# A change to a kernel

A Trainium2 kernel in Tile. Each change is traced through the code before it is run; then its result is given, and at the end why.

## The inputs

From the reference program:

~~~python
kernel_name = 'mk_flamingo_gated_d2_seqx_r4_202b23'
~~~

The reference program's inputs, by name, type and shape:

~~~text
x: float32 [16, 256, 256]
ctx_1024: float32 [16, 77, 256]
fside_BxSxS2_0: float32 [16, 256, 77]
mask_BxSxS2_ik1: int32 [16, 256, 77]
g_xattn: float32 [2]
g_ffn: float32 [2]
L0_xattn_ln1_g: float32 [256]
L0_xattn_ln1_b: float32 [256]
L0_xattn_ln2_g: float32 [256]
L0_xattn_ln2_b: float32 [256]
L0_xattn_Wq: float32 [256, 1024]
L0_xattn_Wkv: float32 [256, 2048]
L0_xattn_Wo: float32 [1024, 256]
L0_ffn_router_w: float32 [8, 256]
L0_ffn_expert_weights: float32 [8, 256, 256]
L1_xattn_wq_k: float32 [256, 256]
L1_xattn_wq_b: float32 [256]
L1_xattn_wk_k: float32 [256, 256]
L1_xattn_wk_b: float32 [256]
L1_xattn_wv_k: float32 [256, 256]
L1_xattn_wv_b: float32 [256]
L1_xattn_wo_k: float32 [256, 256]
L1_xattn_wo_b: float32 [256]
L1_ffn_Wq: float32 [256, 512]
L1_ffn_Wk: float32 [256, 512]
L1_ffn_Wv: float32 [256, 512]
L1_ffn_Wqa: float32 [256, 64]
L1_ffn_Wqb: float32 [64, 512]
L1_ffn_Wka: float32 [256, 64]
L1_ffn_Wkb: float32 [64, 512]
L1_ffn_Wg1a: float32 [256, 16]
L1_ffn_Wg1b: float32 [16, 512]
L1_ffn_bg1: float32 [512]
L1_ffn_Wg2a: float32 [256, 16]
L1_ffn_Wg2b: float32 [16, 512]
L1_ffn_bg2: float32 [512]
L1_ffn_We: float32 [256, 4]
L1_ffn_Wga: float32 [256, 64]
L1_ffn_Wgb: float32 [64, 512]
L1_ffn_norm_w: float32 [64]
L1_ffn_Wo: float32 [512, 256]
~~~

## The kernel

This version passes the check below. Parts that the changes do not touch are left out, as marked.

~~~python
from contextlib import ExitStack
import numpy as np
import concourse.bass as bass
import concourse.tile as tile
from concourse import mybir
from concourse._compat import with_exitstack
from concourse.masks import make_identity
F32 = mybir.dt.float32
I32 = mybir.dt.int32
AF = mybir.ActivationFunctionType
ALU = mybir.AluOpType
AX = mybir.AxisListType
PSUM = bass.MemoryType.PSUM
P = 128
B, S, D = 16, 256, 256
S2 = 77
EPS = 1e-5
V_LN1G, V_LN1B, V_LN2G, V_LN2B, V_QB, V_KB, V_NW, V_ONE, V_GATE, V_N = 0, 2, 4, 6, 8, 10, 12, 13, 14, 18
def bc(ap, shape, *axes):
    for a in axes:
        ap = ap.unsqueeze(a)
    return ap.to_broadcast(list(shape))
E_MOST, R_MOST = 1e30, 1e25
# ... lines 24 to 34 stand in the diff
    with tc.tile_pool(name="flag", bufs=1) as fp:
        check = {n: fp.tile(shape, F32, tag=n, name=n) for n, shape in (
            ("esum", [P, 2 * S]), ("rsum", [P, S]), ("most", [P, 2 * B]), ("uneven", [P, B]),
            ("gates", [P, 2 * B]), ("second", [P, 4]), ("logs", [P, 2 * B]),
            ("rows", [P, 2, 8]), ("rsum2", [P, 2 * B]), ("rsum0", [P, 8 * B]))}
        for x in check.values():
            nc.gpsimd.memset(x, 0.0)
        bad = check["bad"] = fp.tile([1, 1], I32, tag="bad", name="bad")
        layers(tc, t, out, check)
        with tc.If(nc.values_load(bad[0:1, 0:1], min_val=0, max_val=P,
                                  skip_runtime_bounds_check_because="a count of partitions") > 0):
            layers(tc, t, out, None)
@with_exitstack
def layers(ctx: ExitStack, tc: tile.TileContext, t, out, check):
    nc = tc.nc
    fast = check is not None
    cp = ctx.enter_context(tc.tile_pool(name="const", bufs=1))
    st = ctx.enter_context(tc.tile_pool(name="stats", bufs=4))
    io = ctx.enter_context(tc.tile_pool(name="io", bufs=3))
    def const(name, shape, dtype=F32):
        return cp.tile(list(shape), dtype, tag=name, name=name)
    xs, cs = [None] * B, [None] * B
    def load_x(b):
        xs[b] = const(f"x{b}", [P, 2, D])
# ... lines 59 to 62 left out
    def load_w(name, rows, cols, pool=cp):
        w = pool.tile([P, rows // P, cols], F32, tag=name, name=name)
        src = t[name].rearrange("(k p) f -> p k f", p=P)
# ... lines 66 to 69 left out
    s0, s12, s1 = (ctx.enter_context(ExitStack()) for _ in range(3))
    w0 = s0.enter_context(tc.tile_pool(name="s0w", bufs=1))
    w12 = s12.enter_context(tc.tile_pool(name="s12w", bufs=1, side="right"))
    ws1 = s1.enter_context(tc.tile_pool(name="s1w", bufs=1, side="right"))
# ... lines 74 to 81 left out
    vec = const("vec", [P, V_N])
# ... lines 83 to 95 left out
    prio = const("prio", [P, 8])
    nc.sync.dma_start(out=prio, in_=t["prio"])
    wq2, wk2, wv2, wo2 = (load_w(n, D, D, w12) for n in ("wq2", "wk2", "wv2", "wo2"))
    if fast:
        both, own, pmask = (w12.tile(shape, F32, tag=n, name=n) for n, shape in (
            ("both", [P, 2, D]), ("own", [P, 2, 32]), ("pmask", [P, 2])))
        before, offs = (ws1.tile(shape, F32, tag=n, name=n) for n, shape in (
            ("before", [P, P]), ("offs", [P, 2, 2, 8])))
        gbo = const("gbo", [P, D])
        for n, x in (("both", both), ("own", own), ("pmask", pmask), ("before", before),
# ... lines 106 to 113 left out
    make_identity(nc, ident)
    nhalf = const("nhalf", [P, 16])
    nc.gpsimd.memset(nhalf, -0.5)
    ones = const("ones", [P, P])
    nc.gpsimd.memset(ones, 1.0)
    gate = const("gate", [P, 4])
# ... lines 120 to 138 stand in the diff
        rs = st.tile([P, 2, 2], F32, tag="rs", name="rs")
        bst = st.tile([P, 2, 6], F32, tag="bst", name="bst")
        for i in range(n):
            dve.bn_stats(bst[:p, i, :], src[:, i, :])
        for i in range(n):
            dve.bn_aggr(mv[:p, i, :], bst[:p, i, :])
        pool.tensor_scalar(rs[:p, 0, :n], mv[:p, :n, 1], 1.0, EPS, ALU.mult, ALU.add)
        pool.tensor_tensor(rs[:p, 0, :n], rs[:p, 0, :n], nhalf[:p, :n], ALU.pow)
        return mv, rs
    def normed(dst, src, mv, rs, p=P, n=2):
        dve.scalar_tensor_tensor(rs[:p, 1, :n], mv[:p, :n, 0], -1.0, rs[:p, 0, :n], ALU.mult, ALU.mult)
        for i in range(n):
            act.activation(dst[:, i, :], src[:, i, :], AF.Identity, bias=rs[:p, 1, i:i + 1],
                           scale=rs[:p, 0, i:i + 1])
# ... lines 153 to 177 stand in the diff
        with ExitStack() as sx:
            w1 = sx.enter_context(tc.tile_pool(name="s0w1", bufs=1, reuse_waits="tile"))
            w2 = sx.enter_context(tc.tile_pool(name="s0w2", bufs=2, reuse_waits="tile"))
            w3 = sx.enter_context(tc.tile_pool(name="s0w3", bufs=3, reuse_waits="tile"))
            psc = sx.enter_context(tc.tile_pool(name="s0psc", bufs=2, space=PSUM, reuse_waits="tile"))
            pss = sx.enter_context(tc.tile_pool(name="s0ps", bufs=4, space=PSUM, reuse_waits="tile"))
            def bank(name):
                return pss.tile([P, 512], F32, tag="ps", name=name)
            xn, cn, kvT, v, o = {}, {}, {}, {}, {}
            def norms(b):
                y = w1.tile([P, 2, D], F32, tag="y", name="y")
                xn[b] = w2.tile([P, 2, D], F32, tag="xn", name="xn")
                cn[b] = w2.tile([S2, 1, D], F32, tag="cn", name="cn")
                layernorm(y, xs[b], P, 2)
                layernorm(xn[b], y, P, 2)
                layernorm(cn[b], cs[b].unsqueeze(1), S2, 1)
            def keys_values(b):
                kvT[b] = w2.tile([P, 2, NK], F32, tag="kvT", name="kvT")
                for k in range(2):
                    ps = bank("tr")
                    for i in range(2):
                        nc.tensor.transpose(ps[:, i * P:(i + 1) * P], xn[b][:, i, k * P:(k + 1) * P], ident)
# ... lines 200 to 217 left out
            def scores(b, m, i):
# ... lines 219 to 239 left out
                den = st.tile([P, 2], F32, tag="den", name="den")
# ... lines 241 to 244 left out
            def values(b, m, i, p, den):
# ... lines 246 to 248 left out
                for j in range(2):
# ... lines 250 to 252 left out
                    src = ps[:KC, :3 * P].rearrange("p (c q) -> p c q", c=3)
# ... lines 254 to 268 left out
                    oT = w2.tile([P, 8, P], F32, tag="oT", name="oT")
# ... lines 270 to 301 left out
        def __init__(self):
            self.pos = w12.tile([P, B, 2, 2, 2], I32, tag="pos", name="pos")
            self.rows = [tc.dram_tile([8 * ALL_ROWS, D], F32, name=f"rows{n}") for n in range(2)]
            self.out = [tc.dram_tile([8 * ROWS, D], F32, name=f"rows_out{n}") for n in range(2)]
            self.xn, self.xnT, self.mv, self.ps, self.e, self.hs, self.xw = ({} for _ in range(7))
            self.m2, self.add = {}, {}
            self.gathers = [(b, i, k) for p in range(0, B, 2) for k in range(2) for b in (p, p + 1) for i in range(2)]
# ... lines 309 to 390 left out
            at = st.tile([P, 2, 2, 2, 8], F32, tag="at", name="at")
# ... lines 392 to 415 left out
        route = Route()
# ... lines 417 to 427 left out
    def stage0_fast(bank):
        with ExitStack() as sx:
            w1 = sx.enter_context(tc.tile_pool(name="f0w1", bufs=1, reuse_waits="tile"))
            w2 = sx.enter_context(tc.tile_pool(name="f0w2", bufs=2, reuse_waits="tile"))
            psc = sx.enter_context(tc.tile_pool(name="f0psc", bufs=2, space=PSUM, reuse_waits="tile"))
# ... lines 433 to 445 left out
                xn[b] = w1.tile([P, 2, D], F32, tag="xn", name="xn")
# ... lines 447 to 512 left out
                    oT[b] = w1.tile([P, 8, S], F32, tag="oT", name="oT")
# ... lines 514 to 524 left out
                    rd = w2.tile([P, S], F32, tag="rd", name="rd")
# ... lines 526 to 547 left out
            def run(steps, b, g):
                for f, d, *a in steps.get(g, ()):
                    if 0 <= b + d < B:
                        f(b + d, *a)
# ... lines 552 to 605 left out
    if fast:
        s_banks = ctx.enter_context(ExitStack())
        pss = s_banks.enter_context(tc.tile_pool(name="f012ps", bufs=4, space=PSUM, reuse_waits="tile"))
        def shared_bank(name):
            return pss.tile([P, 512], F32, tag="ps", name=name)
# ... lines 611 to 614 left out
    w3 = ctx.enter_context(tc.tile_pool(name="s3w", bufs=1, reuse_waits="tile"))
    def c3(name, shape):
        return w3.tile(list(shape), F32, tag=name, name=name)
    weights = []
    def w3_load(name, shape, src=None):
        x = c3(name, shape)
        src = t[src or name]
# ... lines 622 to 628 left out
    wo3 = w3_load("wo3", [P, 4, D])
    dmask = w3_load("dmask", [P, 2, P if fast else 320], "smask" if fast else "dmask")
    amask = w3_load("amask", [P, 384])
    def load_weights(n):
        for x, src in weights[:n]:
# ... lines 634 to 638 left out
        xnT = pool.tile([P, 2, S], F32, tag="xnT", name="xnT")
        ps = bank("tr")
# ... lines 641 to 645 left out
    def stage1():
        with ExitStack() as sx:
            w2 = sx.enter_context(tc.tile_pool(name="s1w2", bufs=2, reuse_waits="tile"))
            w3_ = sx.enter_context(tc.tile_pool(name="s1w3", bufs=3, reuse_waits="tile"))
            pss = sx.enter_context(tc.tile_pool(name="s1ps", bufs=8, space=PSUM, reuse_waits="tile"))
            def bank(name):
                return pss.tile([P, 512], F32, tag="ps", name=name)
            def route(b):
                xn = w2.tile([P, 2, D], F32, tag="xn", name="xn")
# ... lines 655 to 676 left out
                add = st.tile([P, 2], F32, tag="add", name="add")
# ... lines 678 to 701 left out
    def stage2():
        with ExitStack() as sx:
            w2 = sx.enter_context(tc.tile_pool(name="s2w2", bufs=2, reuse_waits="tile"))
            w3_ = sx.enter_context(tc.tile_pool(name="s2w3", bufs=3, reuse_waits="tile"))
            psc = sx.enter_context(tc.tile_pool(name="s2psc", bufs=2, space=PSUM, reuse_waits="tile"))
            pss = sx.enter_context(tc.tile_pool(name="s2ps", bufs=4, space=PSUM, reuse_waits="tile"))
            def bank(name):
                return pss.tile([P, 512], F32, tag="ps", name=name)
# ... lines 710 to 716 left out
                xn = w2.tile([P, 2, D], F32, tag="xn", name="xn")
# ... lines 718 to 759 left out
                mx = st.tile([P, 16], F32, tag="mx", name="mx")
# ... lines 761 to 763 left out
                den = st.tile([P, 16], F32, tag="den", name="den")
# ... lines 765 to 791 left out
                oT = w2.tile([P, 2, P], F32, tag="oT", name="oT")
# ... lines 793 to 811 left out
    def stage1_fast(keep, prep, bank):
        with ExitStack() as sx:
            w1 = sx.enter_context(tc.tile_pool(name="f1w1", bufs=1, reuse_waits="tile"))
            w2 = sx.enter_context(tc.tile_pool(name="f1w2", bufs=2, reuse_waits="tile"))
            w3_ = sx.enter_context(tc.tile_pool(name="f1w3", bufs=3, reuse_waits="tile"))
            w4 = sx.enter_context(tc.tile_pool(name="f1w4", bufs=4, reuse_waits="tile"))
            psx = sx.enter_context(tc.tile_pool(name="f1ps", bufs=4, space=PSUM, reuse_waits="tile"))
            def own_bank(name):
                return psx.tile([P, 512], F32, tag="ps", name=name)
# ... lines 821 to 940 left out
    class Prepare:
        def __init__(self, keep, keep2, bank):
            self.pool, self.bank, self.mv, self.xn, self.xnT, self.qT = keep2, bank, {}, {}, {}, {}
            self.vd = [keep.tile([S2, 2, D], F32, tag=f"vd{n}", name=f"vd{n}") for n in range(3)]
            for x in self.vd:
                pool.memset(x, 0.0)
            self.qb = keep.tile([P, 2], F32, tag="qb", name="qb")
            dve.tensor_scalar(self.qb, vec[:, V_QB:V_QB + 2], 0.25, None, ALU.mult)
        def stats(self, b):
            self.mv[b] = moments(xs[b])
        def norm(self, b):
            self.xn[b] = self.pool.tile([P, 2, D], F32, tag="xn", name="xn")
            normed(self.xn[b], xs[b], *self.mv.pop(b))
# ... lines 954 to 958 left out
        def turn(self, b):
            x, ps = self.xn.pop(b), self.bank("tr")
            xnT = self.xnT[b] = self.pool.tile([P, 2, S], F32, tag="xnT", name="xnT")
# ... lines 962 to 964 left out
            act.copy(xnT, ps.rearrange("p (k s) -> p k s", k=2))
        def queries(self, b):
            xnT, ps = self.xnT.pop(b), self.bank("q")
            qT = self.qT[b] = self.pool.tile([P, 2, S], F32, tag="qT", name="qT")
            for c in range(2):
                for k in range(2):
                    pe.matmul(ps[:, c * S:(c + 1) * S], wq2[:, k, c * P:(c + 1) * P], xnT[:, k, :],
# ... lines 972 to 983 stand in the diff
                gps[b] = w3_.tile([S2, S], F32, tag="gp", name="gp")
                nc.sync.dma_start(out=gps[b], in_=t["gpT"][b])
            def scores(b, c):
                neg, kd, _ = ctx_side[b]
                qT = prep.qT[b]
                sc = psc.tile([P, 4, 2, S], F32, tag="sc", name="sc")
# ... lines 990 to 994 left out
                act.activation(e, sc[:S2], AF.Exp, bias=neg, accum_out=most[:S2, 2 * b + c:2 * b + c + 1])
                if c == 0:
                    gpx[b] = bank("gpx")
                    act.copy(gpx[b][:S2, :S], gps.pop(b))
            def weigh(b, c, lo, hi):
# ... lines 1000 to 1002 left out
                dve.tensor_tensor(pgs[b, c][:, lo:hi], e[:, lo:hi], bc(gp, [S2, hi - lo, 2, S], 1, 1), ALU.mult)
            def values(b, c):
                if c == 0:
                    oT[b] = w2.tile([P, 2, S], F32, tag="oT", name="oT")
# ... lines 1007 to 1014 left out
                rd = w2.tile([P, S], F32, tag="rd", name="rd")
                act.activation(rd, ps[:, S:], AF.Ln)
                act.activation(rd, rd, AF.Exp, scale=-1.0, accum_out=rsum[:, 2 * b + c:2 * b + c + 1])
                ods[b, c] = ps, rd
            def outputs(b, c):
                ps, rd = ods.pop((b, c))
                x = w2.tile([P, S], F32, tag="dr", name="dr")
                dve.tensor_tensor(x, ps[:, S:], rd, ALU.mult)
                dve.scalar_tensor_tensor(rd, x, 2.0, rd, ALU.subtract, ALU.mult)
                dve.scalar_tensor_tensor(oT[b][:, c, :], ps[:, :S], -1.0, rd, ALU.mult, ALU.mult)
            def project(b):
                ps, x = bank("proj"), oT.pop(b)
                for c in range(2):
                    for i in range(2):
                        pe.matmul(ps[:, i * D:(i + 1) * D], x[:, c, i * P:(i + 1) * P], wo2[:, c, :],
                                  start=c + i == 0, stop=c + i == 2)
                dve.scalar_tensor_tensor(xs[b], ps.rearrange("p (i d) -> p i d", i=2), gate[:, 2:3], xs[b],
                                         ALU.mult, ALU.add)
            def run(f, b, *a):
                if 0 <= b < B:
# ... lines 1035 to 1058 stand in the diff
                    load_weights(1)
            assert not weights and not route.gathers
    def stage3():
        with ExitStack() as sx:
            w1 = sx.enter_context(tc.tile_pool(name="s3w1", bufs=1, reuse_waits="tile"))
            w2 = sx.enter_context(tc.tile_pool(name="s3w2", bufs=2, reuse_waits="tile"))
            pss = sx.enter_context(tc.tile_pool(name="s3ps", bufs=8, space=PSUM, reuse_waits="tile"))
            def bank(name):
                return pss.tile([P, 512], F32, tag="ps", name=name)
            def tokens(i):
                return slice(i * P, (i + 1) * P)
            def prepare(b):
                xn = w2.tile([P, 2, D], F32, tag="xn", name="xn")
                layernorm(xn, xs[b], P, 2)
                xnT = normed_T(w2, bank, xn)
                low = w2.tile([P, 2, S], F32, tag="low", name="low")
                for c in range(2):
                    ps = bank("low")
                    for k in range(2):
                        nc.tensor.matmul(ps[:, :S], la[:, k, c * P:(c + 1) * P], xnT[:, k, :],
                                         start=k == 0, stop=k == 1)
                    if c == 0:
                        nc.vector.tensor_copy(low[:, c, :], ps[:, :S])
# ... lines 1082 to 1090 left out
                _, hot = first_max("e", e, shape)
# ... lines 1092 to 1097 left out
                hT = w2.tile([4, 2, S], F32, tag="hT", name="hT")
                nc.vector.tensor_copy(hT, ps[:4, :].rearrange("p (w s) -> p w s", w=2))
                same = bank("same")
# ... lines 1101 to 1103 left out
                same = same[:, :S].rearrange("p (i s) -> p i s", i=2)
                em = w2.tile([P, 2, 320], F32, tag="em", name="em")
# ... lines 1106 to 1110 left out
                am = w2.tile([P, 384], F32, tag="am", name="am")
# ... lines 1112 to 1115 left out
                gw = w2.tile([P, 2, 512], F32, tag="gw", name="gw")
                for i in range(2):
# ... lines 1118 to 1125 left out
                    mx = st.tile([P, 8], F32, tag="kmx", name="kmx")
# ... lines 1127 to 1129 left out
                    den = st.tile([P, 8], F32, tag="kden", name="kden")
# ... lines 1131 to 1133 left out
                    zs = []
                    lg = w1.tile([P, 3, 512], F32, tag="lg", name="lg")
# ... lines 1136 to 1162 left out
                ee = w2.tile([P, 2, 320], F32, tag="ee", name="ee")
# ... lines 1164 to 1182 left out
            def products(n, qg, kk, hx, am):
                at = w2.tile([P, 2, 384], F32, tag=f"at{n}", name=f"at{n}")
# ... lines 1185 to 1205 left out
            def finish(b, gw, o):
                ss = st.tile([P, 2, 8], F32, tag="ss", name="ss")
                sq = w1.tile([P, 2, 512], F32, tag="sq", name="sq")
# ... lines 1209 to 1216 left out
                for i in range(2):
# ... lines 1218 to 1220 left out
                    oT = w2.tile([P, 4, P], F32, tag="oT", name="oT")
# ... lines 1222 to 1224 left out
                    for m in range(4):
                        nc.tensor.matmul(ps[:, :D], oT[:, m, :], wo3[:, m, :], start=m == 0, stop=m == 3)
                    nc.vector.scalar_tensor_tensor(xs[b][:, i, :], ps[:, :D], gate[:, 3:4], xs[b][:, i, :],
                                                   ALU.mult, ALU.add)
                nc.sync.dma_start(out=out[b].rearrange("(c p) d -> p c d", p=P), in_=xs[b])
            ahead, ended = prepare(0), None
            for u in range(B):
                b, xnT, low, em, am, v, k2, gk, gw, o = ahead
                ready, done = None, []
                for m in range(4):
                    for n in range(2):
                        f = factors(m, n, xnT, low, em, k2, gk)
                        if ready is not None:
                            done.append(products(*ready, am))
# ... lines 1239 to 1241 left out
                            done = []
                    if m == 0 and ended is not None:
                        finish(*ended)
                    if m == 1 and b + 1 < B:
                        ahead = prepare(b + 1)
                done.append(products(*ready, am))
# ... lines 1248 to 1262 stand in the diff
                tc.keep_in_program_order(nc.tensor.matmul(*a, **k))
            def transpose(*a):
                tc.keep_in_program_order(nc.tensor.transpose(*a))
# ... lines 1266 to 1299 stand in the diff
                    transpose(ps[:, 64 * i:64 * i + 64], low[b][64:P, 1, tokens(i)], ident[64:P, 64:P])
                shape = [P, 2, 4]
# ... lines 1302 to 1325 stand in the diff
                matmul(same[:, 0:P], x[0:4, :P], x[0:4, :P], start=True, stop=True)
# ... lines 1327 to 1343 stand in the diff
                ps = bank("zg")
                for m in range(2):
# ... lines 1346 to 1357 stand in the diff
            ee, kq, gq, gz, e2, fq, fk, rd, at, o = {}, {}, {}, {}, {}, {}, {}, {}, {}, {}
            def keys_queries(p):
                b, m, cols = place(p)
                kq[p] = psu.tile([P, 512], F32, tag="kq", name="kq")
                for w, lo in ((wk3, 0), (wq3, S)):
                    for k in range(2):
                        matmul(kq[p][:, lo:lo + S], w[:, k, cols], xnT[b][:, k, :],
                                         start=k == 0, stop=k == 1)
            def decays(p):
                b, m, cols = place(p)
                gq[p] = psu.tile([P, 512], F32, tag="gq", name="gq")
                gz[p] = psu.tile([P, 512], F32, tag="gz", name="gz")
                for n, (ps, mask) in enumerate(((gq[p], dmask), (gz[p], em[b]))):
# ... lines 1371 to 1404 stand in the diff
                ps = psa.tile([P, 2, 512], F32, tag="sc", name="sc")
                for lo, hi, i in ((0, S, 0), (P, S, 1)):
                    for j in range(2):
                        r = slice(64 * j, 64 * j + 64)
                        matmul(ps[:, j, lo + i * P:hi + i * P], k[r, tokens(i)], q[r, lo:hi],
                                         start=True, stop=True)
# ... lines 1411 to 1424 stand in the diff
                    o[b, m // 2] = psu.tile([P, 512], F32, tag="o", name="o")
                ps, a = o[b, m // 2], at.pop(p)
                base = m % 2 * S
                for i, (lo, hi, to) in enumerate(((0, S, base), (S, 3 * P, base + P))):
                    for j in range(2):
                        h = slice((2 * m + j) * 64, (2 * m + j + 1) * 64)
                        matmul(ps[64 * j:64 * j + 64, to:base + S], v[b][:, i, h], a[:, j, lo:hi],
                                         start=i == 0, stop=i == 1)
            sq = {}
            def squares(b, mp):
                if mp == 0:
                    u_[b] = w2.tile([P, 4, S], F32, tag="u", name="u")
# ... lines 1437 to 1453 stand in the diff
                for i in range(2):
# ... lines 1455 to 1461 stand in the diff
            middle = {0: [(lows, 1)], 1: [(scaled, -1, 1)], 2: [(pairs, 1)], 3: [(scaled, 0, 0)]}
            late = {2: [(project, -1)], 3: [(vals, 1), (norm, 2)]}
            by_rows = {0: [(route, 1), (outgates, 0, 0)], 1: [(gates, 1, 0)], 2: [(gates, 1, 1)],
                       3: [(outgates, 0, 1)]}
            def run(steps, p):
# ... lines 1467 to 1475 stand in the diff
            second(0)
            factors(0)
            for p in range(last + 3):
                run(start, p)
                if p < last:
# ... lines 1481 to 1483 left out
                run(middle, p)
                if p + 1 < last:
                    decays(p + 1)
                run(late, p)
                if p < last:
                    products(p, 0)
                run(by_rows, p)
                if p + 1 < last:
                    second(p + 1)
# ... lines 1493 to 1502 left out
    def verdict(ps):
        r = st.tile([P, 10], F32, tag="vr", name="vr")
        bounds = (("esum", E_MOST), ("rsum", R_MOST), ("most", E_MOST), ("uneven", 0.5), ("second", E_MOST),
                  ("logs", E_MOST), ("gates", G_MOST),
                  ("rows", ROWS + 0.5), ("rsum2", R_MOST), ("rsum0", R_MOST))
        for n, (name, bound) in enumerate(bounds):
            dve.tensor_reduce(r[:, n:n + 1], check[name], AX.XY if name == "rows" else AX.X, ALU.max)
            dve.tensor_scalar(r[:, n:n + 1], r[:, n:n + 1], bound, None, ALU.is_lt)
        dve.tensor_reduce(r[:, 0:1], r, AX.X, ALU.min)
        dve.tensor_scalar(r[:, 0:1], r[:, 0:1], 0.0, None, ALU.is_equal)
        nc.tensor.matmul(ps[0:1, 0:1], r[:, 0:1], ones[:, 0:1], start=True, stop=True)
        dve.tensor_copy(check["bad"], ps[0:1, 0:1])
    if fast:
        with tc.tile_pool(name="ctx_side", bufs=1) as keep, tc.tile_pool(name="f12w2", bufs=2) as keep2:
# ... lines 1517 to 1532 stand in the diff
    z = np.zeros
    def cols(v):
        return v.reshape(-1, P).T
    one = z((P, 1), np.float32)
    one[[80, 112]] = 1.0
    vec = np.concatenate(
# ... lines 1539 to 1551 left out
    dmask = np.stack([np.concatenate([chunk, rest, s > u], axis=1),
                      np.concatenate([chunk, rest, s <= u], axis=1)], axis=1)
    amask = np.concatenate([s <= u, np.ones((P, P), bool), s <= u], axis=1) * np.float32(0.125)
# ... lines 1555 to 1589 left out
~~~

## The check

Each version is built for the chip and then run in the instruction-level simulator with its race detector on. The run must end, and the outputs must be finite and agree with the reference within bounds. A version can fail by a data race, a semaphore race, a deadlock, NaN or inf, wrong values, a read of memory that it has not written, or a refusal by the build. The simulator fills memory that was never written with NaN and refuses most reads of bytes that still belong to an earlier tile. Tile gives a tile its slot at its first write; tiles of one tag take their slots in the order in which the code first writes them, while other ready work may be reordered; a deadlock over slots is found when the kernel is built.

## Change 1, to the kernel above

~~~diff
--- before.py
+++ after.py
@@ -24,11 +24,12 @@
 ALL_ROWS, ROWS = B * S // 2, 5 * P
 G_MOST = 7.5
 class Pinned:
-    def __init__(self, tc, engine):
-        self.tc, self.engine = tc, engine
+    def __init__(self, tc, engine, tied=True):
+        self.tc, self.engine, self.tied = tc, engine, tied
     def __getattr__(self, name):
         def call(*a, **k):
-            return self.tc.keep_in_program_order(getattr(self.engine, name)(*a, **k))
+            x = getattr(self.engine, name)(*a, **k)
+            return self.tc.keep_in_program_order(x) if self.tied else x
         return call
 def flamingo_kernel(tc: tile.TileContext, t, out):
     nc = tc.nc
@@ -120,19 +121,20 @@
     nc.scalar.activation(gate, vec[:, V_GATE:V_GATE + 4], AF.Tanh)
     tc.keep_in_program_order(nc.scalar.preload_act_table_set("natural_log_exp_and_others"))
     dve, act, pool, pe = (Pinned(tc, x) for x in (nc.vector, nc.scalar, nc.gpsimd, nc.tensor))
+    dve3, act3, pool3 = free = [Pinned(tc, x, False) for x in (nc.vector, nc.scalar, nc.gpsimd)]
     def rsqrt_eps(out_, in_, scale, n, p=P):
-        nc.gpsimd.tensor_scalar(out_, in_, scale, EPS, ALU.mult, ALU.add)
-        nc.gpsimd.tensor_tensor(out_, out_, nhalf[:p, :n], ALU.pow)
+        pool3.tensor_scalar(out_, in_, scale, EPS, ALU.mult, ALU.add)
+        pool3.tensor_tensor(out_, out_, nhalf[:p, :n], ALU.pow)
     def layernorm(dst, src, p, n):
         bst = st.tile([P, 2, 6], F32, tag="bst", name="bst")
         mv = st.tile([P, 2, 2], F32, tag="mv", name="mv")
         rstd = st.tile([P, 2], F32, tag="rstd", name="rstd")
         for i in range(n):
-            nc.vector.bn_stats(bst[:p, i, :], src[:, i, :])
-            nc.vector.bn_aggr(mv[:p, i, :], bst[:p, i, :])
+            dve3.bn_stats(bst[:p, i, :], src[:, i, :])
+            dve3.bn_aggr(mv[:p, i, :], bst[:p, i, :])
         rsqrt_eps(rstd[:p, :n], mv[:p, :n, 1], 1.0, n, p)
         for i in range(n):
-            nc.vector.tensor_scalar(dst[:, i, :], src[:, i, :], mv[:p, i, 0:1], rstd[:p, i:i + 1],
+            dve3.tensor_scalar(dst[:, i, :], src[:, i, :], mv[:p, i, 0:1], rstd[:p, i:i + 1],
                                     ALU.subtract, ALU.mult)
     def moments(src, p=P, n=2):
         mv = st.tile([P, 2, 2], F32, tag="mv", name="mv")
@@ -153,25 +155,25 @@
     def softmax_last(pool, tag, src, shape):
         a = shape[1]
         mx = st.tile([P, a], F32, tag=tag + "mx", name=tag + "mx")
-        nc.vector.tensor_reduce(mx, src, AX.X, ALU.max)
+        dve3.tensor_reduce(mx, src, AX.X, ALU.max)
         e = pool.tile(shape, F32, tag=tag, name=tag)
-        nc.vector.tensor_tensor(e, src, bc(mx, shape, 2), ALU.subtract)
-        nc.scalar.activation(e, e, AF.Exp)
+        dve3.tensor_tensor(e, src, bc(mx, shape, 2), ALU.subtract)
+        act3.activation(e, e, AF.Exp)
         den = st.tile([P, a], F32, tag=tag + "den", name=tag + "den")
-        nc.vector.tensor_reduce(den, e, AX.X, ALU.add)
-        nc.vector.reciprocal(den, den)
-        nc.gpsimd.tensor_tensor(e, e, bc(den, shape, 2), ALU.mult)
+        dve3.tensor_reduce(den, e, AX.X, ALU.add)
+        dve3.reciprocal(den, den)
+        pool3.tensor_tensor(e, e, bc(den, shape, 2), ALU.mult)
         return e
     def first_max(tag, p, shape):
         n = shape[2]
         m = st.tile([P, shape[1]], F32, tag=tag + "m", name=tag + "m")
-        nc.vector.tensor_reduce(m, p, AX.X, ALU.max)
+        dve3.tensor_reduce(m, p, AX.X, ALU.max)
         q = st.tile(shape, F32, tag=tag + "q", name=tag + "q")
-        nc.vector.tensor_tensor(q, p, bc(m, shape, 2), ALU.is_equal)
-        nc.vector.tensor_tensor(q, q, bc(prio[:, 8 - n:], shape, 1), ALU.mult)
+        dve3.tensor_tensor(q, p, bc(m, shape, 2), ALU.is_equal)
+        dve3.tensor_tensor(q, q, bc(prio[:, 8 - n:], shape, 1), ALU.mult)
         c = st.tile([P, shape[1]], F32, tag=tag + "c", name=tag + "c")
-        nc.vector.tensor_reduce(c, q, AX.X, ALU.max)
-        nc.vector.tensor_tensor(q, q, bc(c, shape, 2), ALU.is_equal)
+        dve3.tensor_reduce(c, q, AX.X, ALU.max)
+        dve3.tensor_tensor(q, q, bc(c, shape, 2), ALU.is_equal)
         return m, q
     NK, KC = S + S2, 111
     def stage0():
@@ -972,12 +974,12 @@
                               start=k == 0, stop=k == 1)
             for c in range(2):
                 act.activation(qT[:, c, :], ps[:, c * S:(c + 1) * S], AF.Identity, bias=self.qb[:, c:c + 1], scale=0.25)
-    def stage2_fast(prep, bank):
+    def stage2_fast(prep, bank, begin):
         with ExitStack() as sx:
             w1 = sx.enter_context(tc.tile_pool(name="f2w1", bufs=1, reuse_waits="tile"))
             w2 = sx.enter_context(tc.tile_pool(name="f2w2", bufs=2, reuse_waits="tile"))
             w3_ = sx.enter_context(tc.tile_pool(name="f2w3", bufs=3, reuse_waits="tile"))
-            psc = sx.enter_context(tc.tile_pool(name="f2psc", bufs=1, space=PSUM, reuse_waits="tile"))
+            psc = sx.enter_context(tc.tile_pool(name="f2psc", bufs=1, space=PSUM, side="right", reuse_waits="tile"))
             most, rsum = check["most"], check["rsum2"]
             es, pgs, oT, gps, gpx, ods = {}, {}, {}, {}, {}, {}
             def load(b):
@@ -1035,24 +1037,33 @@
                     f(b, *a)
             load(0)
             for b in range(B + 1):
+                def early(**n):
+                    for _ in range(n.get({B - 3: "a", B - 2: "b", B - 1: "c", B: "d"}.get(b), 0)):
+                        next(begin)
                 run(load, b + 1)
                 run(scores, b, 0)
                 if b > 0:
                     run(prep.turn, b + 1)
+                else:
+                    prep.queries(1)
                 run(values, b - 1, 1)
                 run(weigh, b, 0, 0, 2)
                 run(outputs, b - 1, 1)
                 run(weigh, b, 0, 2, 4)
+                early(c=1, d=1)
                 route.next_gather()
                 run(scores, b, 1)
-                run(prep.queries, b + 1)
+                if b > 0:
+                    run(prep.queries, b + 1)
+                run(prep.norm, b + 2)
+                early(b=1, c=1, d=1)
                 run(weigh, b, 1, 0, 4)
                 run(project, b - 1)
-                run(prep.norm, b + 2)
                 route.next_gather()
                 run(values, b, 0)
                 run(outputs, b, 0)
                 run(prep.stats, b + 3)
+                early(a=1, c=1, d=1)
                 route.next_gather()
                 run(prep.spread, b + 1)
                 if 2 <= b:
@@ -1248,15 +1259,14 @@
                 values(3, *done, v, o)
                 ended = b, gw, o
             finish(*ended)
-    def stage3_fast():
+    def stage3_fast(early_bank):
         with ExitStack() as sx:
-            w1 = sx.enter_context(tc.tile_pool(name="f3w1", bufs=1, reuse_waits="tile"))
-            w2 = sx.enter_context(tc.tile_pool(name="f3w2", bufs=2, reuse_waits="tile"))
-            psa = sx.enter_context(tc.tile_pool(name="f3psa", bufs=1, space=PSUM, reuse_waits="tile"))
-            psu = sx.enter_context(tc.tile_pool(name="f3psu", bufs=1, space=PSUM, reuse_waits="tile"))
-            pss = sx.enter_context(tc.tile_pool(name="f3ps", bufs=2, space=PSUM, reuse_waits="tile"))
+            w0 = w1 = sx.enter_context(tc.tile_pool(name="f3w0", bufs=1, side="right", reuse_waits="tile"))
+            pss = None
+            def of(b):
+                return w1 if b % 2 else w0
             def bank(name):
-                return pss.tile([P, 512], F32, tag="ps", name=name)
+                return pss.tile([P, 512], F32, tag="ps", name=name) if pss else early_bank(name)
             def tokens(i):
                 return slice(i * P, (i + 1) * P)
             def matmul(*a, **k):
@@ -1266,34 +1276,34 @@
             halves = w1.tile([P, P], F32, tag="halves", name="halves")
             nc.sync.dma_start(out=halves, in_=t["halves"])
             eps = w1.tile([P, 1], F32, tag="eps", name="eps")
-            nc.gpsimd.memset(eps, EPS)
+            pool3.memset(eps, EPS)
             wo = w1.tile([P, 4, D], F32, tag="wo", name="wo")
-            nc.vector.tensor_scalar(wo, wo3, vec[:, V_NW:V_NW + 1], None, ALU.mult)
+            dve3.tensor_scalar(wo, wo3, vec[:, V_NW:V_NW + 1], None, ALU.mult)
             hots = [w1.tile([P, 2, 36], F32, tag=f"hot{n}", name=f"hot{n}") for n in range(2)]
             for h in hots:
-                nc.gpsimd.memset(h, 0.0)
+                pool3.memset(h, 0.0)
             xn, xnT, low, lg, hT, em, am = {}, {}, {}, {}, {}, {}, {}
             v, gw, u_, oT = {}, {}, {}, {}
             def norm(b):
                 pool.tensor_tensor(xs[b], xs[b], bc(gbo, [P, 2, D], 1), ALU.add)
-                xn[b] = w1.tile([P, 2, D], F32, tag="xn", name="xn")
+                xn[b] = w0.tile([P, 2, D], F32, tag="xn", name="xn")
                 layernorm(xn[b], xs[b], P, 2)
             def turn(b):
-                xnT[b] = w2.tile([P, 2, S], F32, tag="xnT", name="xnT")
+                xnT[b] = of(b).tile([P, 2, S], F32, tag="xnT", name="xnT")
                 ps = bank("tr")
                 for k in range(2):
                     for i in range(2):
                         transpose(ps[:, (2 * k + i) * P:(2 * k + i + 1) * P], xn[b][:, i, k * P:(k + 1) * P], ident)
-                nc.scalar.copy(xnT[b], ps.rearrange("p (k s) -> p k s", k=2))
+                act3.copy(xnT[b], ps.rearrange("p (k s) -> p k s", k=2))
             def lows(b):
-                low[b] = w2.tile([P, 2, S], F32, tag="low", name="low")
+                low[b] = of(b).tile([P, 2, S], F32, tag="low", name="low")
                 ps = bank("low")
                 for c in range(2):
                     for k in range(2):
                         matmul(ps[:, c * S:(c + 1) * S], la[:, k, c * P:(c + 1) * P], xnT[b][:, k, :],
                                          start=k == 0, stop=k == 1)
-                nc.vector.tensor_copy(low[b][:, 0, :], ps[:, :S])
-                nc.vector.tensor_scalar(low[b][:, 1, :], ps[:, S:], vec[:, V_ONE:V_ONE + 1], None, ALU.add)
+                dve3.tensor_copy(low[b][:, 0, :], ps[:, :S])
+                dve3.tensor_scalar(low[b][:, 1, :], ps[:, S:], vec[:, V_ONE:V_ONE + 1], None, ALU.add)
             def route(b):
                 ps = bank("rt")
                 for i in range(2):
@@ -1302,24 +1312,24 @@
                 e = softmax_last(st, "e", ps[:, :P].rearrange("p (i e) -> p i e", i=2)[:, :, 17:21], shape)
                 _, h = first_max("e", e, shape)
                 both = hots[b % 2]
-                nc.gpsimd.tensor_copy(both[:, :, 0:4], h)
-                nc.vector.tensor_tensor(both[:, :, 32:36], h, e, ALU.mult)
+                pool3.tensor_copy(both[:, :, 0:4], h)
+                dve3.tensor_tensor(both[:, :, 32:36], h, e, ALU.mult)
             def gates(b, i):
                 if i == 0:
-                    lg[b] = w2.tile([P, 2, 2, 512], F32, tag="lg", name="lg")
+                    lg[b] = of(b).tile([P, 2, 2, 512], F32, tag="lg", name="lg")
                 for n, (lo, hi) in enumerate(((64, 81), (96, 113))):
                     ps = bank("z")
                     matmul(ps, low[b][lo:hi, 1, tokens(i)], lbg[lo:hi, :], start=True, stop=True)
-                    nc.scalar.activation(lg[b][:, i, n, :], ps, AF.Exp, scale=-1.0)
-                nc.scalar.activation(lg[b][:, i], lg[b][:, i], AF.Ln, bias=1.0)
-                nc.vector.tensor_reduce(check["gates"][:, 2 * b + i:2 * b + i + 1],
+                    act3.activation(lg[b][:, i, n, :], ps, AF.Exp, scale=-1.0)
+                act3.activation(lg[b][:, i], lg[b][:, i], AF.Ln, bias=1.0)
+                dve3.tensor_reduce(check["gates"][:, 2 * b + i:2 * b + i + 1],
                                         lg[b][:, i].rearrange("p n f -> p (n f)"), AX.X, ALU.max)
             def turn_hot(b):
                 ps = bank("hT")
                 for i in range(2):
                     transpose(ps[:36, tokens(i)], hots[b % 2][:, i, :], ident)
-                hT[b] = w2.tile([36, S], F32, tag="hT", name="hT")
-                nc.vector.tensor_copy(hT[b], ps[:36, :S])
+                hT[b] = of(b).tile([36, S], F32, tag="hT", name="hT")
+                dve3.tensor_copy(hT[b], ps[:36, :S])
             def pairs(b):
                 x = hT.pop(b)
                 same, both = bank("same"), bank("both")
@@ -1327,17 +1337,17 @@
                 matmul(both[:, 0:S], x[32:36, :P], x[32:36, :], start=True, stop=True)
                 matmul(same[:, P:S], x[0:4, P:], x[0:4, P:], start=True, stop=True)
                 matmul(both[:, S:3 * P], x[32:36, P:], x[32:36, P:], start=True, stop=True)
-                em[b] = w2.tile([P, 2, P], F32, tag="em", name="em")
-                nc.vector.tensor_tensor(em[b], same[:, :S].rearrange("p (i s) -> p i s", i=2), dmask, ALU.mult)
-                am[b] = w2.tile([P, 384], F32, tag="am", name="am")
-                nc.vector.tensor_tensor(am[b], both[:, :384], amask, ALU.mult)
+                em[b] = of(b).tile([P, 2, P], F32, tag="em", name="em")
+                dve3.tensor_tensor(em[b], same[:, :S].rearrange("p (i s) -> p i s", i=2), dmask, ALU.mult)
+                am[b] = of(b).tile([P, 384], F32, tag="am", name="am")
+                dve3.tensor_tensor(am[b], both[:, :384], amask, ALU.mult)
             def vals(b):
-                v[b] = w2.tile([P, 2, 512], F32, tag="v", name="v")
+                v[b] = of(b).tile([P, 2, 512], F32, tag="v", name="v")
                 for i in range(2):
                     ps = bank("v")
                     for k in range(2):
                         matmul(ps, xnT[b][:, k, tokens(i)], wv3[:, k, :], start=k == 0, stop=k == 1)
-                    nc.scalar.copy(v[b][:, i, :], ps)
+                    act3.copy(v[b][:, i, :], ps)
             def outgates(b, i):
                 if i == 0:
                     gw[b] = w2.tile([P, 4, S], F32, tag="gw", name="gw")
@@ -1346,12 +1356,12 @@
                     matmul(ps[:, m * S:(m + 1) * S], lbg[0:64, (2 * i + m) * P:(2 * i + m + 1) * P],
                            low[b][0:64, 1, :], start=True, stop=True)
                 e = w2.tile([P, 512], F32, tag="eg", name="eg")
-                nc.scalar.activation(e, ps, AF.Exp, scale=-1.0)
+                act3.activation(e, ps, AF.Exp, scale=-1.0)
                 zs = w2.tile([P, 512], F32, tag="zs", name="zs")
-                nc.vector.tensor_copy(zs, ps)
-                nc.scalar.activation(e, e, AF.Ln, bias=1.0)
-                nc.scalar.activation(e, e, AF.Exp, scale=-1.0)
-                nc.gpsimd.tensor_tensor(gw[b][:, 2 * i:2 * i + 2, :].rearrange("p m s -> p (m s)"), zs, e, ALU.mult)
+                dve3.tensor_copy(zs, ps)
+                act3.activation(e, e, AF.Ln, bias=1.0)
+                act3.activation(e, e, AF.Exp, scale=-1.0)
+                pool3.tensor_tensor(gw[b][:, 2 * i:2 * i + 2, :].rearrange("p m s -> p (m s)"), zs, e, ALU.mult)
             def place(p):
                 b, m = p // 4, p % 4
                 return b, m, slice(m * P, (m + 1) * P)
@@ -1371,34 +1381,34 @@
                     for i in range(2):
                         matmul(ps[:, tokens(i)], lg[b][:, i, n, cols], mask[:, i, :], start=True, stop=True)
                     ee[p, n] = w2.tile([P, 2, S], F32, tag=f"ee{n}", name=f"ee{n}")
-                    nc.scalar.activation(ee[p, n][:, 0, :], ps[:, :S], AF.Exp)
-                    nc.scalar.activation(ee[p, n][:, 1, :], ps[:, :S], AF.Exp, scale=-1.0)
+                    act3.activation(ee[p, n][:, 0, :], ps[:, :S], AF.Exp)
+                    act3.activation(ee[p, n][:, 1, :], ps[:, :S], AF.Exp, scale=-1.0)
             def second(p):
                 b, m, cols = place(p)
                 matmul(gq[p][:, S:], lbk[:64, cols], low[b][:64, 0, :], start=True, stop=True)
                 matmul(gz[p][:, S:], lbk[64:P, cols], low[b][64:P, 0, :], start=True, stop=True)
                 e2[p] = w2.tile([P, S], F32, tag="e2", name="e2")
-                nc.scalar.activation(e2[p], gz.pop(p)[:, S:], AF.Exp)
+                act3.activation(e2[p], gz.pop(p)[:, S:], AF.Exp)
             def shares(p):
                 ps = bank("den")
                 for i in range(2):
                     matmul(ps[:, 2 * i:2 * i + 2], e2[p][:, tokens(i)], halves[:, 0::64],
                                      start=True, stop=True)
                 rd[p] = st.tile([P, 4], F32, tag="kden", name="kden")
-                nc.vector.tensor_tensor(check["second"], check["second"], ps[:, :4], ALU.max)
-                nc.vector.reciprocal(rd[p], ps[:, :4])
-                nc.gpsimd.tensor_tensor(check["rsum"][:, :4], check["rsum"][:, :4], rd[p], ALU.add)
+                dve3.tensor_tensor(check["second"], check["second"], ps[:, :4], ALU.max)
+                dve3.reciprocal(rd[p], ps[:, :4])
+                pool3.tensor_tensor(check["rsum"][:, :4], check["rsum"][:, :4], rd[p], ALU.add)
             def factors(p):
                 fk[p, 0] = w2.tile([P, 2, S], F32, tag="f0", name="f0")
-                nc.vector.tensor_tensor(fk[p, 0], kq.pop(p).rearrange("p (w s) -> p w s", w=2), ee.pop((p, 0)),
+                dve3.tensor_tensor(fk[p, 0], kq.pop(p).rearrange("p (w s) -> p w s", w=2), ee.pop((p, 0)),
                                         ALU.mult)
                 fq[p, 0] = fk[p, 0][:, 1, :]
                 fk[p, 0] = fk[p, 0][:, 0, :]
                 e = ee.pop((p, 1))
                 fk[p, 1] = w2.tile([P, S], F32, tag="k1", name="k1")
-                nc.gpsimd.tensor_tensor(fk[p, 1], e2[p], e[:, 0, :], ALU.mult)
+                pool3.tensor_tensor(fk[p, 1], e2[p], e[:, 0, :], ALU.mult)
                 fq[p, 1] = w2.tile([P, S], F32, tag="q1", name="q1")
-                nc.vector.tensor_tensor(fq[p, 1], gq.pop(p)[:, S:], e[:, 1, :], ALU.mult)
+                dve3.tensor_tensor(fq[p, 1], gq.pop(p)[:, S:], e[:, 1, :], ALU.mult)
             def products(p, n):
                 b, m, cols = place(p)
                 q, k = fq.pop((p, n)), fk.pop((p, n))
@@ -1411,14 +1421,14 @@
                 a = w2.tile([P, 2, 384], F32, tag=f"at{n}", name=f"at{n}")
                 if n == 0:
                     at[p] = a
-                    nc.vector.tensor_tensor(a, ps[:, :, :384], bc(amask, [P, 2, 384], 1), ALU.mult)
+                    dve3.tensor_tensor(a, ps[:, :, :384], bc(amask, [P, 2, 384], 1), ALU.mult)
                 else:
                     r = rd.pop(p)
                     for lo, hi, i in ((0, S, 0), (S, 3 * P, 1)):
                         for j in range(2):
-                            nc.vector.scalar_tensor_tensor(a[:, j, lo:hi], ps[:, j, lo:hi], r[:, 2 * i + j:2 * i + j + 1],
+                            dve3.scalar_tensor_tensor(a[:, j, lo:hi], ps[:, j, lo:hi], r[:, 2 * i + j:2 * i + j + 1],
                                                            am[b][:, lo:hi], ALU.mult, ALU.mult)
-                    nc.gpsimd.tensor_tensor(at[p], at[p], a, ALU.add)
+                    pool3.tensor_tensor(at[p], at[p], a, ALU.add)
             def values(p):
                 b, m, cols = place(p)
                 if m % 2 == 0:
@@ -1437,17 +1447,17 @@
                     oT[b] = w2.tile([P, 4, S], F32, tag="oT", name="oT")
                 ps = o.pop((b, mp))
                 sq[b, mp] = w2.tile([P, 512], F32, tag="sq", name="sq")
-                nc.scalar.activation(sq[b, mp], ps, AF.Square)
-                nc.vector.tensor_tensor(u_[b][:, 2 * mp:2 * mp + 2, :].rearrange("p m s -> p (m s)"), ps,
+                act3.activation(sq[b, mp], ps, AF.Square)
+                dve3.tensor_tensor(u_[b][:, 2 * mp:2 * mp + 2, :].rearrange("p m s -> p (m s)"), ps,
                                         gw[b][:, 2 * mp:2 * mp + 2, :].rearrange("p m s -> p (m s)"), ALU.mult)
             def scaled(b, mp):
                 ps = bank("ms")
                 matmul(ps, halves, sq.pop((b, mp)), start=True, stop=True)
                 r = w2.tile([P, 512], F32, tag="r", name="r")
-                nc.scalar.activation(r, ps, AF.Ln, bias=eps, scale=1.0 / 64,
+                act3.activation(r, ps, AF.Ln, bias=eps, scale=1.0 / 64,
                                      accum_out=check["logs"][:, 2 * b + mp:2 * b + mp + 1])
-                nc.scalar.activation(r, r, AF.Exp, scale=-0.5)
-                nc.gpsimd.tensor_tensor(oT[b][:, 2 * mp:2 * mp + 2, :].rearrange("p m s -> p (m s)"),
+                act3.activation(r, r, AF.Exp, scale=-0.5)
+                pool3.tensor_tensor(oT[b][:, 2 * mp:2 * mp + 2, :].rearrange("p m s -> p (m s)"),
                                         u_[b][:, 2 * mp:2 * mp + 2, :].rearrange("p m s -> p (m s)"), r, ALU.mult)
             def project(b):
                 ps = bank("proj")
@@ -1455,7 +1465,7 @@
                     for m in range(4):
                         matmul(ps[:, i * D:(i + 1) * D], oT[b][:, m, tokens(i)], wo[:, m, :],
                                          start=m == 0, stop=m == 3)
-                nc.vector.scalar_tensor_tensor(xs[b], ps.rearrange("p (i d) -> p i d", i=2), gate[:, 3:4], xs[b],
+                dve3.scalar_tensor_tensor(xs[b], ps.rearrange("p (i d) -> p i d", i=2), gate[:, 3:4], xs[b],
                                                ALU.mult, ALU.add)
                 nc.sync.dma_start(out=out[b].rearrange("(c p) d -> p c d", p=P), in_=xs[b])
             start = {0: [(turn, 1)], 2: [(turn_hot, 1)]}
@@ -1467,9 +1477,21 @@
                 for f, d, *a in steps.get(p % 4, ()):
                     if 0 <= p // 4 + d < B:
                         f(p // 4 + d, *a)
-            for f, *a in ((norm, 0), (turn, 0), (lows, 0), (route, 0), (gates, 0, 0), (gates, 0, 1), (turn_hot, 0),
-                          (pairs, 0), (vals, 0), (norm, 1)):
+            for x in free:
+                x.tied = True
+            yield
+            for f, *a in ((norm, 0), (turn, 0), (lows, 0), (route, 0), (gates, 0, 0), (gates, 0, 1), (vals, 0),
+                          (turn_hot, 0), (norm, 1), (pairs, 0)):
                 f(*a)
+                yield
+            for x in free:
+                x.tied = False
+            psu = sx.enter_context(tc.tile_pool(name="f3psu", bufs=1, space=PSUM, side="right", reuse_waits="tile"))
+            yield
+            w1 = sx.enter_context(tc.tile_pool(name="f3w1", bufs=1, reuse_waits="tile"))
+            w2 = sx.enter_context(tc.tile_pool(name="f3w2", bufs=2, reuse_waits="tile"))
+            psa = sx.enter_context(tc.tile_pool(name="f3psa", bufs=1, space=PSUM, reuse_waits="tile"))
+            pss = sx.enter_context(tc.tile_pool(name="f3ps", bufs=2, space=PSUM, reuse_waits="tile"))
             last = 4 * B
             keys_queries(0)
             decays(0)
@@ -1517,16 +1539,19 @@
             prep = Prepare(keep, keep2, shared_bank)
             stage1_fast(keep, prep, shared_bank)
             s1.close()
-            stage2_fast(prep, shared_bank)
+            last_stage = stage3_fast(shared_bank)
+            next(last_stage)
+            stage2_fast(prep, shared_bank, last_stage)
+            for _ in range(3):
+                next(last_stage)
         s_banks.close()
+        for _ in last_stage:
+            pass
     else:
         stage1()
         s1.close()
         stage2()
-    s12.close()
-    if fast:
-        stage3_fast()
-    else:
+        s12.close()
         stage3()
 def _arrays(i):
     f = {k: np.asarray(v) for k, v in i.items()}
~~~

### Trace

1. The hunks, in order.
 - `Pinned` gains `tied`.
 - `free` makes untied `dve3, act3, pool3`; the layernorm, softmax and first_max helpers use them.
 - `stage2_fast` takes `begin`, puts `f2psc` on the right, adds `early(...)`, and moves `prep.queries(1)` and `prep.norm`.
 - `stage3_fast` becomes a generator. It has a right-hand pool `f3w0`, `of(b)` by parity, and `bank` falling back to `early_bank`. `psu` opens late on the right; `f3w1`, `f3w2`, `psa` and `pss` open last.
 - The driver calls `next(last_stage)` before `stage2_fast` and drains the generator after `s_banks.close()`. `s12.close()` is no longer called on the fast path.

2. `Pinned`. Does the untied wrapper alter results? With `tied` false it returns the same engine instruction, so the helpers behave as the direct calls did. `dve3, act3, pool3 = free = [...]` binds the names and the list. This closes.

3. Yield count. The first `next` stops at the `yield` after `x.tied = True`. With B = 16, `early` advances once at b=13 (a), once at b=14 (b), three times at b=15 (c) and three times at b=16 (d): 8 steps. These are norm 0, turn, lows, route, gates, gates, vals and turn_hot. The `range(3)` loop then does norm 1, pairs 0, and the pass that sets `tied = False`, opens `psu` and yields. The final `for` opens the remaining pools after `s_banks.close()`. No `StopIteration` can arise; the count agrees.

4. Names in the closures. `w2` and `psu` are bound late. The ten early steps call `norm`, `turn`, `lows`, `route`, `gates`, `vals`, `turn_hot` and `pairs`, which use `w0`, `of(0)`, `st`, `hots` and `bank`. None names `w2`, `psu` or `psa`. `bank` reads `pss`, which is None then, so it uses `early_bank`. All are bound.

5. PSUM banks. `sc` is `[P, 4, 2, S]` F32, 8192 bytes, so four banks on the right; the shared `ps` tag has four. The sum is 8. `psu` has tags kq, gq, gz and o, four banks, opened after `f2psc` has closed with stage 2. After `s_banks.close()`, `psa` (two banks) and `pss` (two) take the left. The total is 8 again; this fits.

6. Shared ring. Could an early step starve on slots? `gpx[b]` is held from `scores(b, 0)` through the third `weigh`. The early steps inside stage 2 hold one bank at a time, evacuated by the step itself. `pairs` holds two, but runs after stage 2. With four slots and these calls tied in program order, no printed line shows a hold of four.

7. Parity slots. `turn(b+1)` at p%4 == 0 of batch b writes the slot of batch b-1. `keys_queries` of b-1 reads xnT up to p = 4(b-1)+3, earlier in program order. At the first trip `turn(1)` uses f3w1 while xnT[0] is in f3w0. In the middle, `turn(8)` during b=7 replaces xnT[6]. At the end, `turn(15)` replaces xnT[13]. This equals two slots of one tag; `lg`, `v`, `em` and `am` are alike. `xn` has one slot: `turn(0)` reads it before `norm(1)` rewrites it. Tile orders that reuse.

8. Stage 2 moves. `prep.queries(1)` at b=0 comes before `scores(0, 1)`. Previously it came after, with `turn(1)` likewise not run at b=0, so xnT[1] comes from earlier code either way. qT for 0 and 1 fill the two `keep2` slots. `prep.norm(b+2)` uses statistics made by `stats(b+3)` on the previous trip. Both close.

9. Early input. `norm(0)` at b=13 rewrites xs[0]. `project(0)` updated it at b=1 and stage 2 does not project batch 0 again. `norm(1)` needs `project(1)` at b=2. Both precede.

10. SBUF. f3w0 adds halves 512, eps, wo 4096, hots 576, xn, xnT and low at 2048 each, lg 8192, hT 1024, em 1024, am 1536 and v 4096: about 27 KB during stage 2. In stage 3 the earlier tiles are redistributed, while w12 stays, at least 8192 + 2048 + 256 + 512 bytes. The totals for `keep`, `io` and stage 2's pools include omitted lines, so no refusal can be derived. The right-hand stack is w12 then f3w0, with s1w closed before, so release order holds.

11. Setup reads at the first `next`. The code before the first `yield` includes `dve3.tensor_scalar(wo, wo3, vec[:, V_NW:V_NW + 1], None, ALU.mult)`. Who writes wo3 before that read? `wo3 = w3_load("wo3", [P, 4, D])` creates the tile; its name is third from last among the loads, before dmask and amask. The printed issuer is `def load_weights(n): for x, src in weights[:n]`, called in stage 2 as `if 2 <= b: load_weights(1)`. Stage 2 ends with `assert not weights and not route.gathers`. Formerly `stage3_fast()` ran wholly after that assertion, so the read of wo3 always followed its load.

12. Now `next(last_stage)` stands before `stage2_fast(prep, shared_bank, last_stage)`. Stage 2 makes load calls at b=2 through 16, up to fifteen, one entry each. About nine names feed the list (among them la, lbk, lbg, wq3, wk3, wv3, wo3, dmask, amask). If the list is still full, wo3 is the eighth and its DMA is traced at b=9, well after the multiply was traced. Even with only three left, its DMA is traced at b=2.

13. Would Tile's ordering rescue this? Tile records dependencies on accesses already traced. A read traced before the only write has no writer to wait for; the later DMA would instead be ordered behind that reader. Leaving `dve3` untied lets the multiply float but does not put the write before it. A tile also gets its slot at its first write, so wo3 would have none at that point. The read would therefore be of unwritten memory.

14. Could wo3 be loaded earlier? Lines 821 to 940 of `stage1_fast` and the rest of the loading helper are left out, so an earlier load cannot be excluded. The printed calls in stage 2 suggest entries remain there, since otherwise `load_weights(1)` would be idle on every trip. The other early uses (la, lbg, wv3, dmask, amask) come from b=13 on. Eleven printed calls precede the step at b=13, enough for about nine entries, so they close where wo3 does not.

15. Weighing. Yield count, banks, parity slots and the stage 2 moves close. SBUF space stays open, with no total to form. The first fault met would be the multiply into `wo`, traced before stage 2 issues the load of wo3. It does not depend on the schedule, but it does depend on no omitted line loading wo3 earlier. The forecast is a read of memory that was never written, with room for a pass if stage 1 already loads it.

Verdict before the run: it reads memory that it has not written, or goes out of bounds (chance of passing: 36 in 100).

### Result

The version read memory that it had not written, or went out of bounds.

~~~text
RuntimeError: Attempt to read data for sbuf tensor wo3_7513 (id: 980) accessed memory that's potentially conflicting with
  - wq0_113 (line 65, id: 23)
~~~

## Trying a fix

Steps 11 to 13 found this fault. The tensor read, `wo3_7513` (id 980), is the operand of the multiply into `wo`; before any load its bytes still conflict with `wq0_113` (line 65, id 23). The multiply must follow stage 2's loads, so it moves there alone.

~~~diff
--- before.py
+++ after.py
@@ -1279,5 +1279,4 @@
             pool3.memset(eps, EPS)
             wo = w1.tile([P, 4, D], F32, tag="wo", name="wo")
-            dve3.tensor_scalar(wo, wo3, vec[:, V_NW:V_NW + 1], None, ALU.mult)
             hots = [w1.tile([P, 2, 36], F32, tag=f"hot{n}", name=f"hot{n}") for n in range(2)]
             for h in hots:
@@ -1487,4 +1486,5 @@
             for x in free:
                 x.tied = False
+            dve3.tensor_scalar(wo, wo3, vec[:, V_NW:V_NW + 1], None, ALU.mult)
             psu = sx.enter_context(tc.tile_pool(name="f3psu", bufs=1, space=PSUM, side="right", reuse_waits="tile"))
             yield
~~~

The multiply is now traced after `assert not weights`, untied, and before `project` first reads `wo`. The build had already reached a simulated read, so the pools fitted; the later first write of `wo` moves one slot in time. The other early readers, `lows`, `gates` and `vals`, come at b=15 and b=16, likely after their loads. A race or a wrong value hidden behind the first message remains possible. Chance of passing: 83 in 100.

The patched version passed the check.

The pass confirms the cause and shows that the patch cures the fault; it was not run on a chip. The multiply is again traced after stage 2, as it was before change 1. That `load_weights` issues the load of `wo3`, and that the other early readers follow their loads, rests on left-out lines; the pass bears it out. "must follow stage 2's loads" is too strong: it need only follow the load of `wo3`. A point after the `yield` that follows `psu`, before `keys_queries(0)`, would serve too (not run).

## Why change 1 failed

The deciding rule comes from the check's statement: most reads of bytes that still belong to an earlier tile are refused. A read traced before the only write of its tile has no load to wait for. Before the change `stage3_fast()` ran wholly after stage 2 and its assertion, which protected the multiply.

A chip would give wrong output too (not run): `wo` would be computed from stale bytes and never recomputed, so every `project` of stage 3 would use wrong weights.

The trace in hindsight. The trace's forecast was right, by the right cause, and steps 11 to 13 decided it.

Step 13's "The read would therefore be of unwritten memory", repeated by step 15, is looser than the message: `wo3` was not yet written, but the refusal was for bytes that conflict with an earlier tile.

Step 12's "About nine names" rested on left-out lines, and so does step 14's argument for the other weights. The result settles step 14's doubt: no earlier load of `wo3` protected the read. Step 10's open SBUF question was settled by the failing run, which was built and reached the simulator; the patched version's pass settles it for the patch too.

To carry over. When a stage becomes a generator whose setup runs before another stage, check for each tile the setup reads that the write it needs is traced before the read; an assertion at the other stage's end that no load is left to issue marks a safe point for those loads, though a read traced after its own load may stand earlier.
